# Pooled image patches through attention layers with nested-width expert gating

A Trainium2 kernel in raw Bass, and a series of changes to it. Each change is traced through the code, then its result is given.

The kernel takes the images in groups of `GRP` = 8 and builds a static plan of small ops for each section (`pro`, `loop`, `pen`, `last`); every engine walks the same plan and issues its own part of each op. Image tiles are loaded into the three slots of `xt`, summed over patches into `psums`, spread by GpSimd into `spread_p` under a row mask, and regrouped by matmuls in `planes`. While one group runs its attention and feed-forward ops, the plan interleaves pooling, routing and expert choice for the groups that follow. Four PSUM banks form a ring, `misc_ps`, whose uses are counted by `plan_ring` and guarded by `misc_full` and `misc_free`. Other hand-overs between engines are ordered by counting semaphores such as `pooled`, `masked` and `planes_out`.

## The inputs

The reference program's inputs, by name, type and shape:

~~~text
x: float32 [64, 12, 224, 224]
L0_tok_channel_weights: float32 [12, 192]
L0_attn_Wq: float32 [192, 192]
L0_attn_bq: float32 [192]
L0_attn_Wk: float32 [192, 192]
L0_attn_bk: float32 [192]
L0_attn_Wv: float32 [192, 192]
L0_attn_bv: float32 [192]
L0_ffn_w_router: float32 [4, 192]
L0_ffn_gamma1: float32 [192]
L0_ffn_beta1: float32 [192]
L0_ffn_w1: float32 [1344, 192]
L0_ffn_b1: float32 [1344]
L0_ffn_w2: float32 [384, 960]
L0_ffn_b2: float32 [384]
~~~

## The kernel

This version passes the check below. Parts that the changes do not touch are left out, as marked.

~~~python
from contextlib import ExitStack
import numpy as np
import concourse.bass as bass
from concourse import mybir
ALU = mybir.AluOpType
ACT = mybir.ActivationFunctionType
AX = mybir.AxisListType
F32 = mybir.dt.float32
F16 = mybir.dt.float16
C, SIDE, PATCH = 12, 224, 16
GRID = SIDE // PATCH
T = GRID * GRID
HT = T // 2
D = 192
DC = D // 2
E = 4
CAP = T // 2
H, DH = 12, 16
HID = 4 * D
F1 = HID + 3 * D
NF = HID // 128
Z = 2 * C + 1
ZS = Z + 1
U = E * ZS
GRP = 8
QUAD = 4
PAIR = 2
TILES = 3
PLANES = PAIR * C // TILES
PP = PLANES * GRID
XROW = PATCH * SIDE
NX = 3
NSTACK = 3
KS = 3 * DH
ODD = 64
MISC = 4
ONE = 1
W_LOADS = 15
W12_LOADS = 5
NP = 8
NRES = 5
REPLACED = -1.0
LATE_W1 = 6
M_PARTS = ((0, HID // 2), (HID // 2, HID), (HID, HID + 2 * D), (HID + 2 * D, F1))
CONST = {}
# ... lines 46 to 51 left out
NCONST = _at
def constants():
    c = np.zeros((128, NCONST), np.float32)
    def put(name, a):
        a = np.asarray(a, np.float32)
        at, w = CONST[name]
        c[: a.shape[0], at:at + w] = a.reshape(a.shape[0], w)
    p, q = np.arange(128)[:, None], np.arange(128)[None, :]
    put("ident", p == q)
    plane = np.zeros((PP, TILES, PAIR * C))
    for t in range(TILES):
        for r in range(PP):
            plane[r, t, t * PLANES + r // GRID] = 1
    put("plane", plane)
    put("mask8", p // 16 == q // 16)
# ... lines 67 to 77 left out
    put("emask", d < (D >> (E - 1 - np.arange(E)))[None, None, :])
    put("last", (np.arange(U) % ZS == Z)[None, :])
    put("rowsel", p[:PP] % GRID == np.arange(GRID)[None, :])
    put("half", np.full((128, 16), -0.5))
    return c
PIECES = GRID // 2
ROUNDS = -(-CAP // 8)
AHEAD = 3
SETUP_TILES = 3
FC2 = 6
FC2_SLOTS = (0, 3, 6, 7, 8, 9)
MIX_LAG = 5
def pooling(dg, m, at, more=True, turn=1.2, behind=3.5):
    ops = []
    for t in range(TILES):
        for p in range(PIECES):
            slot = at[PIECES * t + p]
            ops.append((slot, ("pool", dg, m, t, p)))
        ops.append((slot + 1, ("own_row", dg, m, t)))
        if more or TILES * m + t + NX < TILES * GRP // PAIR:
            ops.append((slot + 2, ("fetch", dg, m, t)))
    ops += [(slot + behind, ("planes", dg, m)), (slot + behind + turn, ("tok", dg, m))]
    return ops
def steadily(start, pace):
    return [start + pace * k for k in range(TILES * PIECES)]
def cost(table, ops):
    return sum(table.get(op[0], 0) for op in ops if op[0] != "fc2" or table is TENSOR or op[3] == FC2 - 1)
def evenly(plan, count, first, end, quiet=(0, 0)):
    room = [0 if quiet[0] <= k < quiet[1] else max(cost(TENSOR, plan[k]) - cost(VECTOR, plan[k]), 0.05)
            for k in range(first, end)]
    upto = np.concatenate([[0], np.cumsum(room)])
    want = (np.arange(count) + 0.5) / count * upto[-1]
    where = np.searchsorted(upto, want, side="right") - 1
    return [first + int(k) for k in where]
def rounds(plan, dg, at):
    credit, r = 0, 0
    while r < ROUNDS:
        credit = min(credit + max(cost(TENSOR, plan[at]) - cost(VECTOR, plan[at]), 0.65), 2)
        if credit > 0:
            plan[at].append(("choose", dg, r))
            credit -= VECTOR["choose"]
            r += 1
        at += 1
    return at
def routing(dg, at, wide=0):
    ops = [(at, ("take", dg)), (at + 1, ("norm1_scale", dg))]
    at += wide / 2
    ops += [(at + 3.5, ("norm1", dg)), (at + 4.5, ("norm1_turn", dg)), (at + 5.5, ("norm1_key", dg)),
            (at + 6.5, ("own_image", dg, 0, 0))]
    at += 7.5
    for i in range(GRP):
        if i + 1 < GRP:
            ops.append((at + 1.2 * i, ("own_image", dg, i + 1, 0)))
        ops.append((at + 1.2 * i, ("first_max", dg, i)))
    at += 1.2 * GRP
    ops += [(at, ("shift1", dg)), (at + 1, ("shift1_turn", dg)), (at + 2, ("shift1_key", dg)),
            (at + 3, ("own_image", dg, 0, 1))]
    at += 4
    for i in range(GRP):
        slot = at + i + i // QUAD
        if i + 1 < GRP:
            ops.append((slot, ("own_image", dg, i + 1, 1)))
        ops.append((slot, ("first_exp", dg, i)))
    for q in range(GRP // QUAD):
        for k, name in enumerate(("first_mix", "stream", "stream_turn", "stream_norm")):
            ops.append((at + (QUAD + 1) * (q + 1) - 0.5 + (k + 0.3 if k else 0), (name, dg, q)))
    at += 14
    ops += [(at, ("gate_scale", dg)), (at + 2 + wide / 2, ("gate_logits", dg)), (at + 5 + wide, ("gates", dg)),
            (at + 7 + wide, ("gate_rows", dg)), (at + 7.5 + wide, ("weigh", dg))]
    at += 8 + wide
    return ops, at
def choosing(dg, at):
    return [(at, ("chosen", dg)), (at + 0.5, ("spread", dg))]
def turning(dg, at):
    ops = [(at, ("turn_u", dg, 0)), (at + 0.5, ("turn_u", dg, 1)), (at + 1, ("project", dg, 0)), (at + 1.7, ("stack", dg, 0))]
    return ops + [(at + 1 + 0.5 * i, ("turn_u", dg, i)) for i in range(2, GRP)]
def in_slots(ops):
    return [(int(np.floor(slot)), op) for slot, op in sorted(ops, key=lambda o: o[0])]
def in_order(ops):
    return [op for _, op in sorted(ops, key=lambda o: o[0])]
def prologue():
# ... lines 159 to 171 left out
    late = pooling(1, 1, steadily(end + 29, 0.65))
    front += [(at + 0.5 * ROUNDS + 1.7 + 0.5 * (op[0] == "tok") if op[0] in ("planes", "tok") else slot, op)
              for slot, op in late]
    plan = [in_order(front + turning(0, at + 0.5 * ROUNDS + 3))] + opening(0, False)
    for slot, op in in_slots(pooling(1, AHEAD - 1, steadily(1, 0.24))):
        if op[0] not in ("planes", "tok"):
            plan[min(slot, len(plan) - 1)].append(op)
    return sum(plan, [])
def opening(dg, tail):
    plan = []
    last = GRP - 1
    for i in range(GRP):
        ops = []
        plan.append(ops)
        if i == 5:
            ops.append(("gate8", dg))
        if i == 0:
            ops += [("project", dg, 1), ("stack", dg, 1)]
        if i == 3:
            ops.append(("project", dg, 2))
        ops.append(("hidden", dg, i))
        if tail:
            if i == 0:
                ops.append(("mix", dg - 1, last, H // QUAD - 1))
            if i == 1:
                ops += [("norm_turn", dg - 1, last, half) for half in range(2)]
            if i == 2:
                ops.append(("norm_back", dg - 1, last))
            if 2 <= i < 2 + FC2 // 2:
                ops += [("fc2", dg - 1, last, k) for k in range(2 * (i - 2), 2 * (i - 2) + 2)]
        if i == 1:
            ops.append(("values", dg, 0))
        if 1 <= i < 7:
            ops += [("peak", dg, 0, h) for h in range(2 * (i - 1), 2 * (i - 1) + 2)]
        if i == 5:
            ops.append(("shift", dg, 0, 0))
    ops.append(("shift", dg, 0, 1))
    return plan
RESIDUAL = {(0, 5): 0, (0, 8): 1, (1, 5): 2, (1, 8): 3, (2, 5): 4, (2, 8): 5, (3, 11): 6, (4, 2): 7}
TAKE = 22
VECTOR = {"peak": 0.45, "choose": 1.05, "first_max": 0.52, "take": 0.9, "norm1_scale": 0.9, "norm1": 0.8, "shift1": 1,
          "stream": 0.9, "stream_norm": 1.2, "gate_scale": 0.2, "gate_logits": 1.8, "gates": 2, "gate_rows": 0.4,
          "weigh": 0.6, "chosen": 0.3, "spread": 2.2, "project": 1.3, "norm_turn": 0.65, "fc2": 0.75, "gate8": 1.2, "tok": 0.25}
TENSOR = {"peak": 0.19, "score": 0.19, "mix": 0.65, "fc2": 0.89, "hidden": 2, "project": 1.33, "values": 0.66,
          "residual": 0.66, "norm_turn": 0.4, "norm_back": 0.34, "shift": 0.2, "turn_u": 0.18, "planes": 1, "tok": 0.15,
          "first_max": 0.66, "first_exp": 0.66, "first_mix": 0.7, "stream": 0.25, "stream_turn": 0.2,
          "stream_norm": 0.5, "norm1_turn": 0.2, "norm1_key": 0.35, "shift1_turn": 0.2, "shift1_key": 0.35}
def body(pool_next, with_next):
    plan = []
    for i in range(GRP):
        fill = [[] for h in range(H)]
        if i:
            fill[2] = [("shift", 0, i, 1)] + fill[2]
# ... lines 225 to 235 left out
        if i + 2 < GRP:
            fill[3 if i else 0].append(("stack", 0, i + 2))
        if i + 3 < GRP:
            fill[10] = [("project", 0, i + 3)] + fill[10]
        for h in range(H):
            ops = []
            plan.append(ops)
            if i + 1 < GRP:
                ops.append(("peak", 0, i + 1, h))
            ops.append(("score", 0, i, h))
            ops += fill[h]
            if h in (MIX_LAG, QUAD + MIX_LAG):
                ops.append(("mix", 0, i, h // QUAD - 1))
            if i and h == MIX_LAG - 4:
                ops.append(("mix", 0, i - 1, H // QUAD - 1))
    if not with_next:
        plan.append([("mix", 0, GRP - 1, H // QUAD - 1)])
        plan.append([("norm_turn", 0, GRP - 1, half) for half in range(2)])
        plan.append([("norm_back", 0, GRP - 1)])
        plan.append([("fc2", 0, GRP - 1, k) for k in range(FC2)])
        return sum(plan, [])
    plan += opening(1, True)
    front, at = routing(1, TAKE, 2)
    for slot, op in in_slots(front):
        plan[slot].append(op)
    began = int(at)
    at = rounds(plan, 1, began)
    quiet = (began, at + 4)
    for slot, op in in_slots(choosing(1, at + 2) + turning(1, at + 4.5)):
        plan[slot].append(op)
    pieces = TILES * PIECES
    at = evenly(plan, pieces * (GRP // PAIR - AHEAD), 0, TAKE - 4)
    front = [(2, ("planes", 1, AHEAD - 1)), (4, ("tok", 1, AHEAD - 1))]
    for m in range(AHEAD, GRP // PAIR):
        front += pooling(1, m, at[pieces * (m - AHEAD):], pool_next)
    if pool_next:
        at = evenly(plan, pieces * AHEAD, TAKE + 1, len(plan) - 3, quiet)
        for m in range(AHEAD):
            front += pooling(2, m, at[pieces * m:], behind=5)
    for slot, op in in_slots(front):
        if op[0] in ("planes", "tok") and op[1:] == (2, AHEAD - 1):
            continue
        into = plan[min(slot, len(plan) - 1)]
        peaks_at = [k for k, other in enumerate(into) if other[0] == "peak"]
        into.insert(peaks_at[0] if slot >= H * GRP and peaks_at else len(into), op)
    return sum(plan, [])
def ring_of(op):
    name, key = op[0], op[1:]
    if name == "hidden":
        ks = [("hid", key + (b,)) for b in range(NF // 2)]
        return ks, ks
# ... lines 287 to 292 left out
    if name == "fc2":
        g, i, k = key
        ks = [("B", (g, i))]
        return (ks if k == 0 else []), (ks if k == FC2 - 1 else [])
    if name in ONE_BANK:
        return [(name, key)], [(name, key)]
    return [], []
ONE_BANK = {"planes", "tok", "norm1_turn", "norm1_key", "first_max", "shift1_turn", "shift1_key", "first_exp",
            "first_mix", "stream", "stream_turn", "stream_norm", "gate_rows", "chosen", "turn_u", "residual", "values",
            "shift", "norm_turn", "norm_back"}
def plan_ring(ops):
    place, count, closed_at, open_ = {}, [0] * MISC, [-MISC + s for s in range(MISC)], set()
    for n, op in enumerate(ops):
        opens, closes = ring_of(op)
        for key in opens:
            free = [s for s in range(MISC) if s not in open_]
            slot = min(free, key=lambda s: closed_at[s])
            place[key] = (slot, count[slot])
            count[slot] += 1
# ... lines 312 to 320 left out
LINKS = {"take": 2, "norm1_scale": 2, "norm1": 1, "shift1": 2, "stream": 1, "stream_norm": 2, "gate_logits": 5,
         "gates": 5, "gate_rows": 1, "choose": 2, "weigh": 1, "gate8": 5}
def link_count(op):
    if op[0] == "choose" and op[2] == ROUNDS - 1:
        return 4
    return LINKS.get(op[0], 0)
def bass_vit_tower(nc, x, cw, Wq, bq, Wk, bk, Wv, bv, w_router, gamma, beta, w1, b1, w2, b2, consts, out):
    B = x.shape[0]
    NG = B // GRP
    sections = {"pro": prologue(), "loop": body(True, True), "pen": body(False, True), "last": body(False, False)}
    sections["first"] = []
    rings = {s: plan_ring(ops) for s, ops in sections.items()}
    links = {s: sum(link_count(op) for op in ops) for s, ops in sections.items()}
    ctx = ExitStack()
    with ctx:
        def sb(name, shape, dt=F32):
            return ctx.enter_context(nc.sbuf_tensor(name, shape, dt))
        def sem(name):
            return ctx.enter_context(nc.semaphore(name))
        cst = sb("cst", [128, NCONST])
        def const(name, rows=128):
            at, w = CONST[name]
            return cst[0:rows, at:at + w]
        ident = const("ident")
        xt = sb("xt", [PP, NX, XROW])
        psums = sb("psums", [PP, 2, TILES, GRID])
        spread_p = sb("spread_p", [PP, TILES, GRID, GRID])
        planesT = sb("planesT", [PAIR * C, T])
        tok_raw = sb("tok_raw", [HT, GRP // PAIR, 96])
        wtok = sb("wtok", [HT, 2, GRP, C])
        tmp = sb("tmp", [HT, 2, GRP, 26])
        var = sb("var", [HT, 8, 2 * GRP])
        a_tok = sb("a_tok", [HT, 2, GRP, 32])
        x_tok = sb("x_tok", [HT, 2, GRP, 16])
        aT = sb("aT", [128, T])
        tT = sb("tT", [128, T])
        tm = sb("tm", [128, 2, T])
        nm1 = sb("nm1", [HT, 2, GRP])
        P1 = sb("P1", [HT, QUAD, 2, T])
# ... lines 360 to 374 left out
        UT = sb("UT", [U, GRP, T])
# ... lines 376 to 392 left out
        WR = sb("WR", [128, 148])
        G4 = sb("G4", [128, QUAD, D])
        WI = sb("WI", [2 * C, 48])
        M = sb("M", [U, F1])
        w2T = sb("w2T", [128, NF + 2, D])
        score_ps, peak_ps = (ctx.enter_context(nc.psum_tensor(f"{n_}_ps", [128, 2, 512], F32)) for n_ in ("score", "peak"))
        misc_ps = [ctx.enter_context(nc.psum_tensor(f"misc{b}", [128, 512], F32)) for b in range(MISC)]
        banks = [score_ps[:, 0, :], score_ps[:, 1, :], peak_ps[:, 0, :], peak_ps[:, 1, :]]
        qk_dram = nc.dram_tensor("qk_scratch", (2, 2, 2, 2, DH, H // 2 * T), F16, kind="Internal").ap()
# ... lines 402 to 416 left out
        G = scratch(Z, D)
# ... lines 418 to 429 left out
        RT = sb("RT", [DC, 2, E])
# ... lines 431 to 433 left out
        L = UT[0:DC, :, :].rearrange("p i t -> p (i t)")[:, 3 * 2 * D:3 * 2 * D + 2 * U].rearrange("p (c e z) -> p c e z", c=2, e=E)
# ... lines 435 to 441 left out
        cst_in = sem("cst_in")
        zeroed = sem("zeroed")
        zeroed_dve = sem("zeroed_dve")
        turn_full, turn_free = sem("turn_full"), sem("turn_free")
        su_dve, su_pe, su_act, g_zero = sem("su_dve"), sem("su_pe"), sem("su_act"), sem("g_zero")
        bias_in = sem("bias_in")
        misc_full = [sem(f"misc_full{s}") for s in range(MISC)]
        misc_free = [sem(f"misc_free{s}") for s in range(MISC)]
        peak_full, peak_free = sem("peak_full"), sem("peak_free")
        score_full, score_free = sem("score_full"), sem("score_free")
        mixed, mixed1 = sem("mixed"), sem("mixed1")
        x_in = [sem(f"x_in{s}") for s in range(NX)]
        pooled, masked = sem("pooled"), sem("masked")
        planes_out = sem("planes_out")
        tokens_out = sem("tokens_out")
        dve_pow, gp_pow = sem("dve_pow"), sem("gp_pow")
        a_ready, aT_ready, tT_ready = sem("a_ready"), sem("aT_ready"), sem("tT_ready")
        tm_ready = sem("tm_ready")
        max1 = sem("max1")
        x_ready = sem("x_ready")
        P1_ready = sem("P1_ready")
        uT_ready = sem("uT_ready")
        z_ready, zT_ready = sem("z_ready"), sem("zT_ready")
        gates_in, gates_exp = sem("gates_in"), sem("gates_exp")
        prob_ready, sel_rows, sel_ready = sem("prob_ready"), sem("sel_rows"), sem("sel_ready")
# ... lines 467 to 484 left out
        class At:
            def __init__(self, section, g):
                self.section, self.g = section, g
                self.place, self.per = rings[section]
                before = {"first": [], "pro": [], "loop": ["pro"], "pen": ["pro"], "last": ["pro", "pen"]}[section]
                self.turns = {"first": 0, "pro": 0, "loop": g, "pen": NG - 2, "last": NG - 2}[section]
                self.base = [sum(rings[s][1][k] for s in before) for k in range(MISC)]
                self.loop_per = rings["loop"][1]
                self.link_base = sum(links[s] for s in before)
                self.links = 0
            def uses(self, key):
                slot, k = self.place[key]
                return slot, self.turns * self.loop_per[slot] + self.base[slot] + k
            def link_at(self, k):
                return self.turns * links["loop"] + self.link_base + self.links + k
        def run(eng, steps):
            def walk(section, g):
                at = At(section, g)
                for op in sections[section]:
                    if op[0] in steps:
                        steps[op[0]](at, g + op[1], *op[1:])
                    at.links += link_count(op)
            walk("pro", 0)
            for g in range(NG - 2):
                walk("loop", g)
            walk("pen", NG - 2)
            walk("last", NG - 1)
        def x_tile(G_, t):
            first_plane = (G_ * (GRP // PAIR) + t // TILES) * PAIR * C + (t % TILES) * PLANES
            return x.rearrange("b c (i k) w -> (b c i) (k w)", k=PATCH)[bass.ds(first_plane * GRID, PP), :]
        def settled(eng):
            eng.sem_inc(waited, 1)
        turns = []
        for m in range(3):
            turns.append(([(wa_in[:, m, o, DC * c:DC * c + DC], DC * (2 * c + o), DC, DC)
                           for c in range(2) for o in range(2)], wa_T[:, m, :, :].rearrange("p c e -> p (c e)")))
        turns.append(([(wr_in[:, DC * c:DC * c + DC], E * c, E, DC) for c in range(2)],
                      RT[:, :, :].rearrange("p c e -> p (c e)")))
        turns.append(([(cwc[:, DC * c:DC * c + DC], C * c, C, DC) for c in range(2)],
                      cwcT[:, :, C:2 * C]))
        turns.append(([(Gc[:, DC * c:DC * c + DC], Z * c, Z, DC) for c in range(2)],
                      GcT[:, :, :].rearrange("p c e -> p (c e)")))
        NT = len(turns)
        late_turns = []
        for c in range(2):
            for f0 in range(0, 11, 4):
                fs = range(f0, min(f0 + 4, 11))
                end = min(128 * (fs[-1] + 1), F1)
                late_turns.append(([(w1_in[0:min(128, F1 - 128 * f), f, DC * c:DC * c + DC], 128 * (f - f0),
                                min(128, F1 - 128 * f), DC) for f in fs], w1T[:, c, 128 * f0:end]))
        for f0 in range(0, NF, 2):
            late_turns.append(([(w2_sum[:, o, 128 * f:128 * f + 128], D * (f - f0) + DC * o, DC, 128)
# ... lines 537 to 542 left out
        def _(sp):
# ... lines 544 to 561 left out
            for t in range(NX + 1, NX + SETUP_TILES):
                sp.wait_ge(pooled, t - NX + 1)
                sp.dma_start(xt[:, t % NX, :], x_tile(0, t)).then_inc(x_in[t % NX], 16)
            sp.wait_ge(pooled, TILES * GRP // PAIR - 1)
            sp.dma_start(w1_in[:, 0:10, :], w1[0:1280, :].rearrange("(f p) d -> p f d", p=128)).then_inc(w12_in, 16)
            sp.dma_start(w1_in[0:F1 - 1280, 10, :], w1[1280:F1, :]).then_inc(w12_in, 16)
# ... lines 568 to 573 left out
            def project(at, G_, dg, i):
                n_ = G_ * GRP + i
                sp.wait_ge(hi_ready, 2 * n_ + 2)
                sp.wait_ge(lo_ready, 2 * n_ + 2)
                sp.dma_start(qk_dram[i % 2].rearrange("c m s d (h t) -> (d h) (c m s) t", t=T),
                             qk16[:, :, :, :].rearrange("p c j t -> p (c j) t")).then_inc(qk_out, 16)
# ... lines 580 to 593 left out
            def shift(at, G_, dg, i, part):
                n_ = G_ * GRP + i
                sp.wait_ge(shift_ready, 2 * n_ + part + 1)
                for c in range(2):
                    sp.dma_start(qs[ODD * c + KS:ODD * c + KS + 1, i % NSTACK, 3 * part:3 * part + 3, :],
                                 shiftT[3 * c:3 * c + 3, part, :]).then_inc(shift_in[part], 16)
            def fc2(at, G_, dg, i, k):
                if k == FC2 - 1:
                    n_ = G_ * GRP + i
                    sp.wait_ge(fin_ready, n_ + 1 + ONE)
                    sp.dma_start(out[bass.ds(n_, 1)].rearrange("a (h p) d -> p (a h) d", p=HT),
                                 fin[:, i % 2, :, :]).then_inc(out_done[i % 2], 16)
# ... lines 606 to 609 left out
        def _(pe):
# ... lines 611 to 648 left out
            pe.matmul(banks[1][:, 0:128], const("rep13", 13), A_rep[:, :, :].rearrange("p a b -> p (a b)"),
                      start=True, stop=True).then_inc(su_pe, 1)
            pe.matmul(banks[2][:, 128:276], const("rep25", Z), S_rep[:, :], start=True, stop=True) \
                .then_inc(su_pe, 1)
# ... lines 653 to 658 left out
            def ring(at, *key):
                slot, k = at.uses(key)
                pe.wait_ge(misc_free[slot], k)
                return misc_ps[slot], misc_full[slot]
            def fuse(at, G_, dg, part):
                if part < 2:
                    if part == 0:
# ... lines 666 to 682 left out
                mm.then_inc(su_pe, 1)
            def planes(at, G_, dg, m):
                ps, full = ring(at, "planes", (dg, m))
                pe.wait_ge(masked, 4 * G_ + m + 1)
                for t in range(TILES):
                    mm = pe.matmul(ps[0:PAIR * C, 0:T],
                                   const("plane", PP)[:, PAIR * C * t:PAIR * C * t + PAIR * C],
                                   spread_p[:, t, :, :].rearrange("p a b -> p (a b)"),
                                   start=(t == 0), stop=(t == TILES - 1))
                mm.then_inc(full, 1)
# ... lines 693 to 699 left out
            def turn_x(at, key, ready, n_):
                ps, full = ring(at, *key)
                pe.wait_ge(ready, n_)
                for h in range(2):
                    mm = pe.transpose(ps[:, HT * h:HT * h + HT], x_tok[:, h, :, :], ident[0:HT, 0:HT])
                mm.then_inc(full, 1)
            def norm1_turn(at, G_, dg):
                turn_x(at, ("norm1_turn", (dg,)), a_ready, G_ + 1)
            def norm1_key(at, G_, dg):
                ps, full = ring(at, "norm1_key", (dg,))
                pe.wait_ge(aT_ready, 2 * G_ + 1)
                pe.matmul(ps[:, 0:T], Abd[:, 0, :], aT[:, :], start=True, stop=True).then_inc(full, 1)
            def first_max(at, G_, dg, i):
                ps, full = ring(at, "first_max", (dg, i))
# ... lines 714 to 718 left out
            def shift1_turn(at, G_, dg):
                turn_x(at, ("shift1_turn", (dg,)), x_ready, G_ + 1)
            def shift1_key(at, G_, dg):
                ps, full = ring(at, "shift1_key", (dg,))
                pe.wait_ge(aT_ready, 2 * G_ + 2)
                pe.matmul(ps[:, 0:T], Abd[:, 1, :], xT[:, :], start=True, stop=True).then_inc(full, 1)
            def first_exp(at, G_, dg, i):
                ps, full = ring(at, "first_exp", (dg, i))
# ... lines 727 to 740 left out
            def stream(at, G_, dg, q):
                ps, full = ring(at, "stream", (dg, q))
                pe.wait_ge(uT_ready, 2 * G_ + q + 1)
                for h in range(2):
                    mm = pe.transpose(ps[0:HT, 128 * h:128 * h + 128], uT[:, HT * h:HT * h + HT], ident)
                mm.then_inc(full, 1)
# ... lines 747 to 760 left out
            def gate_rows(at, G_, dg):
                ps, full = ring(at, "gate_rows", (dg,))
                pe.wait_ge(prob_ready, G_ + 1)
                for h in range(2):
                    mm = pe.transpose(ps[0:GRP * E, HT * h:HT * h + HT], prob[:, h, :], ident[0:HT, 0:HT])
                mm.then_inc(full, 1)
# ... lines 767 to 781 left out
            def residual(at, G_, dg, i):
                ps, full = ring(at, "residual", (dg, i))
                for h in range(2):
                    mm = pe.matmul(ps[0:HT, D * h:D * h + D], zT[:, i // QUAD, HT * h:HT * h + HT],
                                   G4[:, i % QUAD, :], start=True, stop=True)
                mm.then_inc(full, 1)
# ... lines 788 to 810 left out
            def values(at, G_, dg, i):
                ps, full = ring(at, "values", (dg, i))
                for h in range(2):
                    mm = pe.matmul(ps[0:HT, D * h:D * h + D], UT[:, i, HT * h:HT * h + HT],
                                   M[:, HID + 2 * D:F1], start=True, stop=True)
                mm.then_inc(full, 1)
# ... lines 817 to 829 left out
            def shift(at, G_, dg, i, part):
                ps, full = ring(at, "shift", (dg, i, part))
                pe.wait_ge(peaks_ready, 2 * (GRP * G_ + i) + part + 1)
                for q in range(2):
                    mm = pe.transpose(ps[0:6, HT * q:HT * q + HT], peaks[:, part, q, :, :], ident[0:HT, 0:HT])
                mm.then_inc(full, 1)
# ... lines 836 to 896 left out
        def _(act):
            act.dma_start(xt[:, 0, :], x_tile(0, 0)).then_inc(x_in[0], 16)
            act.wait_ge(w_in, 16 * W_LOADS)
            for t in range(1, NX):
                act.dma_start(xt[:, t, :], x_tile(0, t)).then_inc(x_in[t], 16)
            act.wait_ge(pooled, 1)
            act.dma_start(xt[:, 0, :], x_tile(0, NX)).then_inc(x_in[0], 16)
            for n_, (parts, dst) in enumerate(turns):
                if n_ == NT - 1:
# ... lines 906 to 914 left out
                act.copy(dst, src).then_inc(turn_free, 1)
            def fuse(at, G_, dg, part):
                if part < 2:
                    for n_ in range(LATE_W1 * part, LATE_W1 if part == 0 else len(late_turns)):
                        parts, dst = late_turns[n_]
                        act.wait_ge(late_full, n_ + 1)
# ... lines 921 to 926 left out
                        dst = dst.rearrange("u (m c d h) -> u m c d h", m=2, c=2, d=DH)
                        src = src.rearrange("u (m h c d) -> u m c d h", m=2, c=2, d=DH)
                        act.copy(dst[:, 0], src[:, 0])
                        dst, src = dst[:, 1], src[:, 1]
                    last = act.copy(dst, src)
                last.then_inc(su_act, 1)
            def ring(at, *key):
                slot, k = at.uses(key)
                act.wait_ge(misc_full[slot], k + 1)
                return misc_ps[slot], misc_free[slot]
            def fetch(at, G_, dg, m, t):
                n_ = TILES * m + t
                act.wait_ge(pooled, 12 * G_ + n_ + 1)
                over, n_ = divmod(n_ + NX, TILES * GRP // PAIR)
                act.dma_start(xt[:, n_ % NX, :], x_tile(G_ + over, n_)).then_inc(x_in[n_ % NX], 16)
            def planes(at, G_, dg, m):
                ps, free = ring(at, "planes", (dg, m))
                evac(planesT[:, :], ps[0:PAIR * C, 0:T], free, planes_out, 4 * G_ + m + 1)
            def evac(dst, src, free, ready, n_):
                act.copy(dst, src).then_inc(ready, 1)
                act.wait_ge(ready, n_)
                act.sem_inc(free, 1)
            def norm1_turn(at, G_, dg):
                ps, free = ring(at, "norm1_turn", (dg,))
                evac(aT[:, :], ps[:, 0:T], free, aT_ready, 2 * G_ + 1)
            def norm1_key(at, G_, dg):
                ps, free = ring(at, "norm1_key", (dg,))
                evac(tT[:, :], ps[:, 0:T], free, tT_ready, 2 * G_ + 1)
            def shift1_turn(at, G_, dg):
                ps, free = ring(at, "shift1_turn", (dg,))
                evac(xT[:, :], ps[:, 0:T], free, aT_ready, 2 * G_ + 2)
            def shift1_key(at, G_, dg):
                ps, free = ring(at, "shift1_key", (dg,))
                act.wait_ge(tm_ready, 2 * GRP * G_ + GRP)
                evac(tT[:, :], ps[:, 0:T], free, tT_ready, 2 * G_ + 2)
# ... lines 962 to 973 left out
            def stream_turn(at, G_, dg, q):
                ps, free = ring(at, "stream_turn", (dg, q))
                evac(zT[:, q, :], ps[:, 0:T], free, zT_ready, 2 * G_ + q + 1)
            def gate_exp(at, G_, dg):
                act.wait_ge(gates_in, G_ + 1)
                act.activation(soft[:, 1, :], soft[:, 0, :], ACT.Exp).then_inc(gates_exp, 1)
            def residual(at, G_, dg, i):
                ps, free = ring(at, "residual", (dg, i))
                act.wait_ge(fin_ready, GRP * G_ + max(i - NRES + 1, 0) + ONE)
                for h in range(2):
                    last = act.activation(resid[:, i % NRES, h, :], ps[0:HT, D * h:D * h + D], ACT.Identity,
# ... lines 985 to 988 left out
            def values(at, G_, dg, i):
                ps, free = ring(at, "values", (dg, i))
                evac(vals[:, i % 2, :, :, 0:DH], ps[0:HT, 0:2 * D].rearrange("p (a h d) -> p a h d", a=2, d=DH),
                     free, vals_ready, GRP * G_ + i + 1)
            def turn_u(at, G_, dg, i):
                ps, free = ring(at, "turn_u", (dg, i))
                evac(UT[:, i, :], ps[0:U, 0:T], free, UT_ready, GRP * G_ + i + 1)
            def hidden(at, G_, dg, i):
                for b in range(NF // 2):
                    ps, free = ring(at, "hid", (dg, i, b))
                    act.activation(hid[:, i, 2 * b:2 * b + 2, :].rearrange("p a b -> p (a b)"),
                                   ps[:, 0:2 * T], ACT.Gelu).then_inc(free, 1)
# ... lines 1001 to 1008 left out
            def shift(at, G_, dg, i, part):
                n_ = GRP * G_ + i
                ps, free = ring(at, "shift", (dg, i, part))
                act.wait_ge(shift_in[part], 32 * n_ + ONE)
                evac(shiftT[:, part, :], ps[0:6, 0:T], free, shift_ready, 2 * n_ + part + 1)
# ... lines 1014 to 1021 left out
            def mix(at, G_, dg, i, c):
                n_ = 3 * (GRP * G_ + i) + c
                slot, k = at.uses(("O", (dg, i, c)))
                act.wait_ge(mixed, QUAD * (n_ + 1))
                act.sem_inc(misc_full[slot], 1)
                act.wait_ge(on_ready, 2 * (GRP * G_ + i) + ONE)
                evac(oT[:, c, :], misc_ps[slot][:, 0:T], misc_free[slot], oT_ready, n_ + 1)
            def norm_back(at, G_, dg, i):
                n_ = GRP * G_ + i
                ps, free = ring(at, "norm_back", (dg, i))
                act.wait_ge(gated, n_ + ONE)
                evac(onT[0:DC, :, :].rearrange("p a b -> p (a b)"), ps[0:DC, 0:2 * T], free, onT_ready, n_ + 1)
            run(act, {"fuse": fuse, "fetch": fetch, "planes": planes, "norm1_turn": norm1_turn,
                      "norm1_key": norm1_key, "shift1_turn": shift1_turn, "shift1_key": shift1_key,
                      "first_exp": first_exp, "first_mix": first_mix, "stream_turn": stream_turn,
                      "gate_logits": gate_exp, "turn_u": turn_u, "residual": residual, "values": values,
                      "hidden": hidden, "project": project, "shift": shift, "score": score, "mix": mix,
                      "norm_back": norm_back})
        @block.vector
        def _(dve):
            def ring(at, *key):
                slot, k_ = at.uses(key)
                dve.wait_ge(misc_full[slot], k_ + 1)
                return misc_ps[slot], misc_free[slot]
            state = [0]
            def chain(at, ins):
                state[0] += 1
                ins.then_inc(link, 1)
                dve.wait_ge(link, at.link_at(state[0]))
            def linked(op, count):
                assert state[0] == count, (op, state[0])
                state[0] = 0
            def pool(at, G_, dg, m, t, p):
                n_ = TILES * m + t
                if p == 0:
                    dve.wait_ge(x_in[n_ % NX], 16 * (TILES * (GRP // PAIR) // NX * G_ + n_ // NX + 1))
                    dve.wait_ge(masked, 4 * G_ + max(m - 1, 0))
                v = xt[:, n_ % NX, :].rearrange("p (k j w) -> p j k w", k=PATCH, w=PATCH)
                last = dve.tensor_reduce(psums[:, m % 2, t, 2 * p:2 * p + 2], v[:, 2 * p:2 * p + 2, :, :],
                                         AX.XY, ALU.add)
                if p == PIECES - 1:
                    last.then_inc(pooled, 1)
            def fuse(at, G_, dg, part):
                if part == 0:
                    dve.wait_ge(w12_in, 16 * W12_LOADS)
                    dve.tensor_tensor(w2_sum, w2_in[:, 0:2, :], w2_in[:, 2:4, :], ALU.add).then_inc(su_dve, 1)
                    dve.tensor_tensor(b2_in[:, 2, :], b2_in[:, 0, :], b2_in[:, 1, :], ALU.add).then_inc(su_dve, 1)
            def tok(at, G_, dg, m):
                ps, free = ring(at, "tok", (dg, m))
                dve.tensor_copy(tok_raw[:, m, :], ps[0:HT, 0:96]).then_inc(free, 1)
            def take(at, G_, dg):
                slot, k_ = at.uses(("tok", (dg, GRP // PAIR - 1)))
                dve.wait_ge(misc_free[slot], k_ + 1)
                v = tok_raw[:, :, :].rearrange("p m (h w x) -> p m h w x", h=2, w=2)
# ... lines 1076 to 1097 left out
            def first_max(at, G_, dg, i):
                ps, free = ring(at, "first_max", (dg, i))
                dve.tensor_reduce(nm1[:, :, i], ps[0:HT, 0:2 * T].rearrange("p (h k) -> p h k", h=2),
                                  AX.X, ALU.max, negate=True).then_inc(free, 1)
            def shift1(at, G_, dg):
                slot, k_ = at.uses(("first_max", (dg, GRP - 1)))
# ... lines 1104 to 1140 left out
            def wide(a):
                return a.unsqueeze(2).broadcast_to([HT, 2 * GRP, E])
            s0, s1, s2 = (soft[:, k_, :].rearrange("p (n e) -> p n e", e=E) for k_ in range(3))
            def gate_scale(at, G_, dg):
                dve.tensor_scalar(var[:, 1, :], var[:, 3, :], 1e-5, None, ALU.add).then_inc(dve_pow, 1)
# ... lines 1146 to 1168 left out
            def gate_rows(at, G_, dg):
                ps, free = ring(at, "gate_rows", (dg,))
                chain(at, dve.tensor_copy(rows[:, :], ps[0:GRP * E, 0:T]))
                dve.sem_inc(free, 1)
                linked("gate_rows", 1)
# ... lines 1174 to 1184 left out
            def weigh(at, G_, dg):
                chain(at, dve.tensor_tensor(zs[:, :, 0:Z], z_tok[:, :, :, 0:Z].rearrange("p h i c -> p (h i) c"),
                                            var[:, 7, :].unsqueeze(2).broadcast_to([HT, 2 * GRP, Z]), ALU.mult))
                linked("weigh", 1)
            def chosen(at, G_, dg):
                ps, free = ring(at, "chosen", (dg,))
                dve.tensor_copy(sel[:, :, :].rearrange("p h w -> p (h w)"), ps[0:HT, 0:64]).then_inc(sel_ready, 1)
                dve.wait_ge(sel_ready, G_ + 1)
                dve.sem_inc(free, 1)
# ... lines 1194 to 1224 left out
            def peak(at, G_, dg, i, h):
# ... lines 1226 to 1229 left out
                dve.tensor_reduce(peaks[:, h // 6, :, :, h % 6 // 2].rearrange("p q s -> p s q"),
                                  peak_ps[0:HT, :, 0:2 * T].rearrange("p s (q k) -> p s q k", q=2),
                                  AX.X, ALU.max, negate=True).then_inc(peak_free, 1)
                if h % 6 == 4:
                    dve.wait_ge(peak_free, n_ + ONE)
# ... lines 1235 to 1276 left out
            def done(ins):
                nonlocal k
                k += 1
                ins.then_inc(zeroed_dve, 1)
                dve.wait_ge(zeroed_dve, k)
# ... lines 1282 to 1309 left out
            last.then_inc(su_dve, 1)
            for p in range(PIECES):
                pool(first, 0, 0, 0, 2, p)
            dve.wait_ge(su_pe, 9)
            done(dve.tensor_tensor(Abd[:, 0, :], banks[1][:, 0:128], const("mask8"), ALU.mult))
# ... lines 1315 to 1320 left out
            dve.tensor_copy(WI[:, 24:48], ident[0:24, 0:24]).then_inc(su_dve, 1)
            run(dve, {"fuse": fuse, "pool": pool, "tok": tok, "take": take, "norm1_scale": norm1_scale, "norm1": norm1,
                      "first_max": first_max, "shift1": shift1, "stream": stream, "stream_norm": stream_norm,
                      "gate_scale": gate_scale, "gate_logits": gate_logits, "gates": gates,
                      "gate_rows": gate_rows, "weigh": weigh, "choose": choose, "chosen": chosen, "spread": spread,
                      "gate8": gates8, "project": project, "peak": peak, "norm_turn": norm_turn, "fc2": fc2})
        @block.gpsimd
        def _(pool_e):
            gp = pool_e
            gp.memset(G, 0.0).then_inc(g_zero, 1)
            gp.memset(ks[ODD // 2:ODD, :, :, :], 1.0)
            gp.memset(ks[ODD + ODD // 2:2 * ODD, :, :, :], 1.0).then_inc(zeroed, 1)
            gp.wait_ge(zeroed, 1)
            gp.wait_ge(cst_in, 16)
            def own_row(at, G_, dg, m, t):
                if t == 0:
                    gp.wait_ge(planes_out, 4 * G_ + m)
                gp.wait_ge(pooled, 12 * G_ + TILES * m + t + 1)
                last = gp.tensor_tensor(
                    spread_p[:, t, :, :],
                    psums[:, m % 2, t, :].unsqueeze(1).broadcast_to([PP, GRID, GRID]),
                    const("rowsel", PP).unsqueeze(2).broadcast_to([PP, GRID, GRID]), ALU.mult)
                if t == TILES - 1:
                    last.then_inc(masked, 1)
            def rsqrt(G_, n_):
                gp.wait_ge(dve_pow, 3 * G_ + n_)
                gp.tensor_tensor(var[:, 2, :], var[:, 1, :], const("half", HT), ALU.pow).then_inc(gp_pow, 1)
            def norm1_scale(at, G_, dg):
                rsqrt(G_, 1)
            def gate_scale(at, G_, dg):
                rsqrt(G_, 2)
            def gate_logits(at, G_, dg):
                rsqrt(G_, 3)
            def own_image(at, G_, dg, i, second):
                if i == 0:
                    gp.wait_ge(tT_ready, 2 * G_ + second + 1)
                if i >= 2:
                    slot, k_ = at.uses((("first_max", "first_exp")[second], (dg, i - 2)))
                    gp.wait_ge(misc_full[slot], k_ + 1)
                settled(gp)
                gp.tensor_scalar(tm[:, i % 2, :], tT[:, :], const("col8")[:, i:i + 1], 1.0, ALU.mult, ALU.mult) \
                    .then_inc(tm_ready, 1)
            def fc2(at, G_, dg, i, k_):
                if k_ == FC2 - 1:
                    n_ = GRP * G_ + i
                    gp.wait_ge(gated, n_ + 1 + ONE)
                    gp.wait_ge(resid_ready, n_ + 1)
                    gp.tensor_tensor(fin[:, i % 2, :, :], fin[:, i % 2, :, :], resid[:, i % NRES, :, :], ALU.add) \
                        .then_inc(fin_ready, 1)
            run(gp, {"own_row": own_row, "norm1_scale": norm1_scale, "gate_scale": gate_scale,
                     "gate_logits": gate_logits, "own_image": own_image, "fc2": fc2})
_INS = ["x", "L0_tok_channel_weights", "L0_attn_Wq", "L0_attn_bq", "L0_attn_Wk", "L0_attn_bk", "L0_attn_Wv",
        "L0_attn_bv", "L0_ffn_w_router", "L0_ffn_gamma1", "L0_ffn_beta1", "L0_ffn_w1", "L0_ffn_b1",
        "L0_ffn_w2", "L0_ffn_b2"]
def kernel(**inputs):
# ... lines 1376 to 1379 left out
    for name in _INS:
        a = np.ascontiguousarray(inputs[name])
        arrays[f"in_{name}_dram"] = a
        args.append(nc.dram_tensor(f"in_{name}_dram", a.shape, mybir.dt.from_np(a.dtype), kind="ExternalInput").ap())
    arrays["in_consts_dram"] = constants()
    args.append(nc.dram_tensor("in_consts_dram", (128, NCONST), F32, kind="ExternalInput").ap())
    shape = (inputs["x"].shape[0], T, D)
    args.append(nc.dram_tensor("out_0_dram", shape, F32, kind="ExternalOutput").ap())
# ... lines 1388 to 1391 left out
~~~

## The check

Each version is built for the chip and then run in the instruction-level simulator with its race detector on. The run must end, and the outputs must be finite and agree with the reference within bounds. A version can fail by a data race (a PSUM bank conflict among them), a semaphore race, a deadlock, NaN or inf, wrong values, a read of memory that it has not written, or a refusal by the build. The simulator fills memory that was never written with NaN and refuses most reads of bytes that still belong to an earlier tile.

## Change 1, to the kernel above

~~~diff
--- before.py
+++ after.py
@@ -87,15 +87,22 @@
 FC2 = 6
 FC2_SLOTS = (0, 3, 6, 7, 8, 9)
 MIX_LAG = 5
-def pooling(dg, m, at, more=True, turn=1.2, behind=3.5):
+def pooling(dg, m, at, more=True, turn=1.2, behind=3.5, split=False):
     ops = []
     for t in range(TILES):
-        for p in range(PIECES):
-            slot = at[PIECES * t + p]
-            ops.append((slot, ("pool", dg, m, t, p)))
+        if split and t == SPLIT:
+            first, until = at[PIECES] + 0.5, at[2 * PIECES - 1] + 1
+            for j in range(GRID):
+                slot = first + (until - first) * j / GRID
+                ops.append((slot, ("window", dg, m, t, j)))
+        else:
+            for p in range(PIECES):
+                slot = at[PIECES * (t - (split and t > SPLIT)) + p]
+                ops.append((slot, ("pool", dg, m, t, p)))
         ops.append((slot + 1, ("own_row", dg, m, t)))
         if more or TILES * m + t + NX < TILES * GRP // PAIR:
             ops.append((slot + 2, ("fetch", dg, m, t)))
+    slot = max(slot, until) if split else slot
     ops += [(slot + behind, ("planes", dg, m)), (slot + behind + turn, ("tok", dg, m))]
     return ops
 def steadily(start, pace):
@@ -209,6 +216,7 @@
     return plan
 RESIDUAL = {(0, 5): 0, (0, 8): 1, (1, 5): 2, (1, 8): 3, (2, 5): 4, (2, 8): 5, (3, 11): 6, (4, 2): 7}
 TAKE = 22
+SPLIT = 1
 VECTOR = {"peak": 0.45, "choose": 1.05, "first_max": 0.52, "take": 0.9, "norm1_scale": 0.9, "norm1": 0.8, "shift1": 1,
           "stream": 0.9, "stream_norm": 1.2, "gate_scale": 0.2, "gate_logits": 1.8, "gates": 2, "gate_rows": 0.4,
           "weigh": 0.6, "chosen": 0.3, "spread": 2.2, "project": 1.3, "norm_turn": 0.65, "fc2": 0.75, "gate8": 1.2, "tok": 0.25}
@@ -263,15 +271,15 @@
     quiet = (began, at + 4)
     for slot, op in in_slots(choosing(1, at + 2) + turning(1, at + 4.5)):
         plan[slot].append(op)
-    pieces = TILES * PIECES
+    pieces = (TILES - 1) * PIECES
     at = evenly(plan, pieces * (GRP // PAIR - AHEAD), 0, TAKE - 4)
     front = [(2, ("planes", 1, AHEAD - 1)), (4, ("tok", 1, AHEAD - 1))]
     for m in range(AHEAD, GRP // PAIR):
-        front += pooling(1, m, at[pieces * (m - AHEAD):], pool_next)
+        front += pooling(1, m, at[pieces * (m - AHEAD):], pool_next, split=True)
     if pool_next:
         at = evenly(plan, pieces * AHEAD, TAKE + 1, len(plan) - 3, quiet)
         for m in range(AHEAD):
-            front += pooling(2, m, at[pieces * m:], behind=5)
+            front += pooling(2, m, at[pieces * m:], behind=5, split=True)
     for slot, op in in_slots(front):
         if op[0] in ("planes", "tok") and op[1:] == (2, AHEAD - 1):
             continue
@@ -344,6 +352,7 @@
         ident = const("ident")
         xt = sb("xt", [PP, NX, XROW])
         psums = sb("psums", [PP, 2, TILES, GRID])
+        spent = sb("spent", [PP, PATCH, PATCH])
         spread_p = sb("spread_p", [PP, TILES, GRID, GRID])
         planesT = sb("planesT", [PAIR * C, T])
         tok_raw = sb("tok_raw", [HT, GRP // PAIR, 96])
@@ -451,7 +460,7 @@
         score_full, score_free = sem("score_full"), sem("score_free")
         mixed, mixed1 = sem("mixed"), sem("mixed1")
         x_in = [sem(f"x_in{s}") for s in range(NX)]
-        pooled, masked = sem("pooled"), sem("masked")
+        pooled, pooled_act, masked = sem("pooled"), sem("pooled_act"), sem("masked")
         planes_out = sem("planes_out")
         tokens_out = sem("tokens_out")
         dve_pow, gp_pow = sem("dve_pow"), sem("gp_pow")
@@ -512,6 +521,16 @@
         def x_tile(G_, t):
             first_plane = (G_ * (GRP // PAIR) + t // TILES) * PAIR * C + (t % TILES) * PLANES
             return x.rearrange("b c (i k) w -> (b c i) (k w)", k=PATCH)[bass.ds(first_plane * GRID, PP), :]
+        def windowed(G_, n_):
+            return n_ % TILES == SPLIT and (G_ > 1 or (G_ == 1 and n_ >= TILES * AHEAD))
+        def done_by(act_too, G_, n_):
+            per = TILES * GRP // PAIR
+            return sum(windowed(*divmod(k, per)) == act_too for k in range(per * G_ + n_ + 1))
+        def wait_pooled(eng, G_, n_):
+            if windowed(G_, n_):
+                eng.wait_ge(pooled_act, done_by(True, G_, n_))
+            else:
+                eng.wait_ge(pooled, done_by(False, G_, n_))
         def settled(eng):
             eng.sem_inc(waited, 1)
         turns = []
@@ -936,9 +955,19 @@
                 return misc_ps[slot], misc_free[slot]
             def fetch(at, G_, dg, m, t):
                 n_ = TILES * m + t
-                act.wait_ge(pooled, 12 * G_ + n_ + 1)
+                wait_pooled(act, G_, n_)
                 over, n_ = divmod(n_ + NX, TILES * GRP // PAIR)
                 act.dma_start(xt[:, n_ % NX, :], x_tile(G_ + over, n_)).then_inc(x_in[n_ % NX], 16)
+            def window(at, G_, dg, m, t, j):
+                n_ = TILES * m + t
+                if j == 0:
+                    act.wait_ge(x_in[n_ % NX], 16 * (TILES * (GRP // PAIR) // NX * G_ + n_ // NX + 1))
+                    act.wait_ge(masked, 4 * G_ + max(m - 1, 0))
+                v = xt[:, n_ % NX, :].rearrange("p (k j w) -> p j k w", k=PATCH, w=PATCH)
+                last = act.activation(spent[:, :, :], v[:, j, :, :], ACT.Identity,
+                                      accum_out=psums[:, m % 2, t, j:j + 1])
+                if j == GRID - 1:
+                    last.then_inc(pooled_act, 1)
             def planes(at, G_, dg, m):
                 ps, free = ring(at, "planes", (dg, m))
                 evac(planesT[:, :], ps[0:PAIR * C, 0:T], free, planes_out, 4 * G_ + m + 1)
@@ -1031,7 +1060,7 @@
                 ps, free = ring(at, "norm_back", (dg, i))
                 act.wait_ge(gated, n_ + ONE)
                 evac(onT[0:DC, :, :].rearrange("p a b -> p (a b)"), ps[0:DC, 0:2 * T], free, onT_ready, n_ + 1)
-            run(act, {"fuse": fuse, "fetch": fetch, "planes": planes, "norm1_turn": norm1_turn,
+            run(act, {"fuse": fuse, "window": window, "fetch": fetch, "planes": planes, "norm1_turn": norm1_turn,
                       "norm1_key": norm1_key, "shift1_turn": shift1_turn, "shift1_key": shift1_key,
                       "first_exp": first_exp, "first_mix": first_mix, "stream_turn": stream_turn,
                       "gate_logits": gate_exp, "turn_u": turn_u, "residual": residual, "values": values,
@@ -1335,7 +1364,7 @@
             def own_row(at, G_, dg, m, t):
                 if t == 0:
                     gp.wait_ge(planes_out, 4 * G_ + m)
-                gp.wait_ge(pooled, 12 * G_ + TILES * m + t + 1)
+                wait_pooled(gp, G_, TILES * m + t)
                 last = gp.tensor_tensor(
                     spread_p[:, t, :, :],
                     psums[:, m % 2, t, :].unsqueeze(1).broadcast_to([PP, GRID, GRID]),
~~~

The change moves pooling of the middle tile in steady state from `pool` to a ScalarE `window` op, which sums each window through `accum_out` and counts on `pooled_act`. Two things are to be checked: whether successive activations writing the single `spent` buffer are ordered against each other, and whether the `own_row` that increments `masked` is issued after the other two tiles' `own_row`.

`spent` holds 16 x 16 floats per partition, and all 14 `window` ops of a tile pass the same `spent[:, :, :]` as output. Both waits stand under `if j == 0:`, and the one increment, on `pooled_act`, hangs on `j == GRID - 1`. For `m` = 3 the entries of `at` lie in slots 0 to 17. With `at[7]` and `at[13]` d slots apart, the windows fill d + 1 slots, so up to d = 12 two of them share a slot and follow each other with no wait between. A larger d would need eight entries in slots 0 to 4, whose printed `peak` and `score` weigh the minimum 0.05, against 0.58 with a `mix`.

The Trainium skill's "ScalarE: Activation LUTs" states that back-to-back activations overlap, so the two writes race on `spent`. The diff never reads `spent`, so a chip's sums would not suffer.

Tile 1's `own_row` sorts 0.96 - d/14 slots behind tile 2's, which carries `masked`. This second fault exposes `spread_p`, but `planes` stands at `at[13] + 4.5`, behind the windows.

Verdict: it fails with a data race.

Result: the version failed with a data race.

~~~text
RaceCondition: Single-core race (core 0)
WRITE(spent) without proper synchronization with prior op WRITE(spent) which is Activation instruction #127, but this WRITE is only synchronized with Activation instructions through #125.
Prior Instruction I-13658 : ACT Activation wait:S[masked]>=6 out=[dt.float32@spent_set:[[256, 112], [1, 256]], dt.float32@psums_set+56:[[84, 112], [1, 1]]] in=[dt.float32@xt_set+3584:[[10752, 112], [224, 16], [1, 16]], 0, 1, 0] func=ActivationFunctionType.Identity 
Current Instruction I-13659 : ACT Activation out=[dt.float32@spent_set:[[256, 112], [1, 256]], dt.float32@psums_set+57:[[84, 112], [1, 1]]] in=[dt.float32@xt_set+3600:[[10752, 112], [224, 16], [1, 16]], 0, 1, 0] func=ActivationFunctionType.Identity 
~~~

## Change 2, to the kernel above

~~~diff
--- before.py
+++ after.py
@@ -87,15 +87,22 @@
 FC2 = 6
 FC2_SLOTS = (0, 3, 6, 7, 8, 9)
 MIX_LAG = 5
-def pooling(dg, m, at, more=True, turn=1.2, behind=3.5):
+def pooling(dg, m, at, more=True, turn=1.2, behind=3.5, split=False):
     ops = []
     for t in range(TILES):
-        for p in range(PIECES):
-            slot = at[PIECES * t + p]
-            ops.append((slot, ("pool", dg, m, t, p)))
+        if split and t == SPLIT:
+            first, until = at[PIECES] + 0.5, at[2 * PIECES - 1] + 1
+            for j in range(GRID):
+                slot = first + (until - first) * j / GRID
+                ops.append((slot, ("window", dg, m, t, j)))
+        else:
+            for p in range(PIECES):
+                slot = at[PIECES * (t - (split and t > SPLIT)) + p]
+                ops.append((slot, ("pool", dg, m, t, p)))
         ops.append((slot + 1, ("own_row", dg, m, t)))
         if more or TILES * m + t + NX < TILES * GRP // PAIR:
             ops.append((slot + 2, ("fetch", dg, m, t)))
+    slot = max(slot, until) if split else slot
     ops += [(slot + behind, ("planes", dg, m)), (slot + behind + turn, ("tok", dg, m))]
     return ops
 def steadily(start, pace):
@@ -209,6 +216,7 @@
     return plan
 RESIDUAL = {(0, 5): 0, (0, 8): 1, (1, 5): 2, (1, 8): 3, (2, 5): 4, (2, 8): 5, (3, 11): 6, (4, 2): 7}
 TAKE = 22
+SPLIT = 1
 VECTOR = {"peak": 0.45, "choose": 1.05, "first_max": 0.52, "take": 0.9, "norm1_scale": 0.9, "norm1": 0.8, "shift1": 1,
           "stream": 0.9, "stream_norm": 1.2, "gate_scale": 0.2, "gate_logits": 1.8, "gates": 2, "gate_rows": 0.4,
           "weigh": 0.6, "chosen": 0.3, "spread": 2.2, "project": 1.3, "norm_turn": 0.65, "fc2": 0.75, "gate8": 1.2, "tok": 0.25}
@@ -263,15 +271,15 @@
     quiet = (began, at + 4)
     for slot, op in in_slots(choosing(1, at + 2) + turning(1, at + 4.5)):
         plan[slot].append(op)
-    pieces = TILES * PIECES
+    pieces = (TILES - 1) * PIECES
     at = evenly(plan, pieces * (GRP // PAIR - AHEAD), 0, TAKE - 4)
     front = [(2, ("planes", 1, AHEAD - 1)), (4, ("tok", 1, AHEAD - 1))]
     for m in range(AHEAD, GRP // PAIR):
-        front += pooling(1, m, at[pieces * (m - AHEAD):], pool_next)
+        front += pooling(1, m, at[pieces * (m - AHEAD):], pool_next, split=True)
     if pool_next:
         at = evenly(plan, pieces * AHEAD, TAKE + 1, len(plan) - 3, quiet)
         for m in range(AHEAD):
-            front += pooling(2, m, at[pieces * m:], behind=5)
+            front += pooling(2, m, at[pieces * m:], behind=5, split=True)
     for slot, op in in_slots(front):
         if op[0] in ("planes", "tok") and op[1:] == (2, AHEAD - 1):
             continue
@@ -344,6 +352,7 @@
         ident = const("ident")
         xt = sb("xt", [PP, NX, XROW])
         psums = sb("psums", [PP, 2, TILES, GRID])
+        spent = sb("spent", [PP, GRID, PATCH, PATCH])
         spread_p = sb("spread_p", [PP, TILES, GRID, GRID])
         planesT = sb("planesT", [PAIR * C, T])
         tok_raw = sb("tok_raw", [HT, GRP // PAIR, 96])
@@ -451,7 +460,7 @@
         score_full, score_free = sem("score_full"), sem("score_free")
         mixed, mixed1 = sem("mixed"), sem("mixed1")
         x_in = [sem(f"x_in{s}") for s in range(NX)]
-        pooled, masked = sem("pooled"), sem("masked")
+        pooled, pooled_act, masked = sem("pooled"), sem("pooled_act"), sem("masked")
         planes_out = sem("planes_out")
         tokens_out = sem("tokens_out")
         dve_pow, gp_pow = sem("dve_pow"), sem("gp_pow")
@@ -512,6 +521,16 @@
         def x_tile(G_, t):
             first_plane = (G_ * (GRP // PAIR) + t // TILES) * PAIR * C + (t % TILES) * PLANES
             return x.rearrange("b c (i k) w -> (b c i) (k w)", k=PATCH)[bass.ds(first_plane * GRID, PP), :]
+        def windowed(G_, n_):
+            return n_ % TILES == SPLIT and (G_ > 1 or (G_ == 1 and n_ >= TILES * AHEAD))
+        def done_by(act_too, G_, n_):
+            per = TILES * GRP // PAIR
+            return sum(windowed(*divmod(k, per)) == act_too for k in range(per * G_ + n_ + 1))
+        def wait_pooled(eng, G_, n_):
+            if windowed(G_, n_):
+                eng.wait_ge(pooled_act, done_by(True, G_, n_))
+            else:
+                eng.wait_ge(pooled, done_by(False, G_, n_))
         def settled(eng):
             eng.sem_inc(waited, 1)
         turns = []
@@ -936,9 +955,20 @@
                 return misc_ps[slot], misc_free[slot]
             def fetch(at, G_, dg, m, t):
                 n_ = TILES * m + t
-                act.wait_ge(pooled, 12 * G_ + n_ + 1)
+                wait_pooled(act, G_, n_)
                 over, n_ = divmod(n_ + NX, TILES * GRP // PAIR)
                 act.dma_start(xt[:, n_ % NX, :], x_tile(G_ + over, n_)).then_inc(x_in[n_ % NX], 16)
+            def window(at, G_, dg, m, t, j):
+                n_ = TILES * m + t
+                if j == 0:
+                    act.wait_ge(x_in[n_ % NX], 16 * (TILES * (GRP // PAIR) // NX * G_ + n_ // NX + 1))
+                    act.wait_ge(masked, 4 * G_ + max(m - 1, 0))
+                    act.wait_ge(pooled_act, done_by(True, G_, n_) - 1)
+                v = xt[:, n_ % NX, :].rearrange("p (k j w) -> p j k w", k=PATCH, w=PATCH)
+                last = act.activation(spent[:, j, :, :], v[:, j, :, :], ACT.Identity,
+                                      accum_out=psums[:, m % 2, t, j:j + 1])
+                if j == GRID - 1:
+                    last.then_inc(pooled_act, 1)
             def planes(at, G_, dg, m):
                 ps, free = ring(at, "planes", (dg, m))
                 evac(planesT[:, :], ps[0:PAIR * C, 0:T], free, planes_out, 4 * G_ + m + 1)
@@ -1031,7 +1061,7 @@
                 ps, free = ring(at, "norm_back", (dg, i))
                 act.wait_ge(gated, n_ + ONE)
                 evac(onT[0:DC, :, :].rearrange("p a b -> p (a b)"), ps[0:DC, 0:2 * T], free, onT_ready, n_ + 1)
-            run(act, {"fuse": fuse, "fetch": fetch, "planes": planes, "norm1_turn": norm1_turn,
+            run(act, {"fuse": fuse, "window": window, "fetch": fetch, "planes": planes, "norm1_turn": norm1_turn,
                       "norm1_key": norm1_key, "shift1_turn": shift1_turn, "shift1_key": shift1_key,
                       "first_exp": first_exp, "first_mix": first_mix, "stream_turn": stream_turn,
                       "gate_logits": gate_exp, "turn_u": turn_u, "residual": residual, "values": values,
@@ -1335,7 +1365,7 @@
             def own_row(at, G_, dg, m, t):
                 if t == 0:
                     gp.wait_ge(planes_out, 4 * G_ + m)
-                gp.wait_ge(pooled, 12 * G_ + TILES * m + t + 1)
+                wait_pooled(gp, G_, TILES * m + t)
                 last = gp.tensor_tensor(
                     spread_p[:, t, :, :],
                     psums[:, m % 2, t, :].unsqueeze(1).broadcast_to([PP, GRID, GRID]),
~~~

The change moves pooling of the middle tile in steady state to a ScalarE `window` op, with one `spent` plane per window and a wait on `pooled_act` before reuse. Two things are to be checked: whether all three `own_row` writes to `spread_p` are covered when `masked` is incremented, and whether that wait orders each write to `spent` after the previous tile's.

Only tile 2's `own_row`, at `at[13] + 1`, increments `masked`. Tile 1's loop leaves `slot` at `at[7]` + 0.5 + (d + 0.5) * 13/14, with d = `at[13]` - `at[7]`, so its `own_row` lies 0.96 - d/14 later. For `m` = 3 all entries lie in slots 0 to 17; d = 14 would need eight of the 14 in slots 0 to 3, whose printed ops weigh the minimum 0.05, against 0.58 with a `mix`. `in_slots` therefore puts tile 1 last. `planes` on TensorE waits for `masked` and reads `spread_p[:, 1]` while GpSimd's write of it may still be unfinished: a data race, and stale sums on a chip.

Each window has its own `spent[:, j, :, :]`. The wait value `done_by(True, G_, n_) - 1` counts every earlier windowed tile, incremented at its last window, and the Trainium skill's PSUM page calls ScalarE's queue strict FIFO. Reuse of `spent` is ordered.

A last entry in slot 17 also puts `tok` at 22.7, behind the `take` that waits for it; `planes`, at 21.5, reads first.

Verdict: it fails with a data race.

Result: the version failed with a data race.

~~~text
RaceCondition: Single-core race (core 0)
READ(spread_p) without proper synchronization with prior op WRITE(spread_p) which is Pool instruction #51, but this READ is only synchronized with Pool instructions through #50.
Prior Instruction I-24352 :  PL TensorTensor wait:S[pooled_act]>=1 out=[dt.float32@spread_p_set+196:[[588, 112], [1, 196]]] in=[dt.float32@psums_set+56:[[84, 112], [0, 14], [1, 14]], dt.float32@cst_set+1032:[[1062, 112], [1, 14], [0, 14]]] op=AluOpType.mult 
Current Instruction I-2152 :  PE Matmult out=[dt.float32@misc0_set:[[512, 24], [1, 196]]] in=[dt.float32@spread_p_set+196:[[588, 112], [1, 196]], dt.float32@cst_set+152:[[1062, 112], [1, 24]]] start_tensor_calc=False stop_tensor_calc=False tile_size=(128, 32) tile_position=(0, 0) 
~~~

## Change 3, to the kernel above

~~~diff
--- before.py
+++ after.py
@@ -87,15 +87,23 @@
 FC2 = 6
 FC2_SLOTS = (0, 3, 6, 7, 8, 9)
 MIX_LAG = 5
-def pooling(dg, m, at, more=True, turn=1.2, behind=3.5):
-    ops = []
+def pooling(dg, m, at, more=True, turn=1.2, behind=3, split=False):
+    ops, row = [], 0
     for t in range(TILES):
-        for p in range(PIECES):
-            slot = at[PIECES * t + p]
-            ops.append((slot, ("pool", dg, m, t, p)))
-        ops.append((slot + 1, ("own_row", dg, m, t)))
+        if split and t == SPLIT:
+            first, until = at[PIECES] + 0.5, at[2 * PIECES - 1] + 0.4
+            for j in range(GRID):
+                slot = first + (until - first) * j / GRID
+                ops.append((slot, ("window", dg, m, t, j)))
+        else:
+            for p in range(PIECES):
+                slot = at[PIECES * (t - (split and t > SPLIT)) + p]
+                ops.append((slot, ("pool", dg, m, t, p)))
+        row = max(slot + 1, row + 0.1)
+        ops.append((row, ("own_row", dg, m, t)))
         if more or TILES * m + t + NX < TILES * GRP // PAIR:
             ops.append((slot + 2, ("fetch", dg, m, t)))
+    slot = max(slot, until) if split else slot
     ops += [(slot + behind, ("planes", dg, m)), (slot + behind + turn, ("tok", dg, m))]
     return ops
 def steadily(start, pace):
@@ -209,6 +217,7 @@
     return plan
 RESIDUAL = {(0, 5): 0, (0, 8): 1, (1, 5): 2, (1, 8): 3, (2, 5): 4, (2, 8): 5, (3, 11): 6, (4, 2): 7}
 TAKE = 22
+SPLIT = 1
 VECTOR = {"peak": 0.45, "choose": 1.05, "first_max": 0.52, "take": 0.9, "norm1_scale": 0.9, "norm1": 0.8, "shift1": 1,
           "stream": 0.9, "stream_norm": 1.2, "gate_scale": 0.2, "gate_logits": 1.8, "gates": 2, "gate_rows": 0.4,
           "weigh": 0.6, "chosen": 0.3, "spread": 2.2, "project": 1.3, "norm_turn": 0.65, "fc2": 0.75, "gate8": 1.2, "tok": 0.25}
@@ -263,15 +272,15 @@
     quiet = (began, at + 4)
     for slot, op in in_slots(choosing(1, at + 2) + turning(1, at + 4.5)):
         plan[slot].append(op)
-    pieces = TILES * PIECES
+    pieces = (TILES - 1) * PIECES
     at = evenly(plan, pieces * (GRP // PAIR - AHEAD), 0, TAKE - 4)
     front = [(2, ("planes", 1, AHEAD - 1)), (4, ("tok", 1, AHEAD - 1))]
     for m in range(AHEAD, GRP // PAIR):
-        front += pooling(1, m, at[pieces * (m - AHEAD):], pool_next)
+        front += pooling(1, m, at[pieces * (m - AHEAD):], pool_next, split=True)
     if pool_next:
         at = evenly(plan, pieces * AHEAD, TAKE + 1, len(plan) - 3, quiet)
         for m in range(AHEAD):
-            front += pooling(2, m, at[pieces * m:], behind=5)
+            front += pooling(2, m, at[pieces * m:], behind=5, split=True)
     for slot, op in in_slots(front):
         if op[0] in ("planes", "tok") and op[1:] == (2, AHEAD - 1):
             continue
@@ -344,6 +353,7 @@
         ident = const("ident")
         xt = sb("xt", [PP, NX, XROW])
         psums = sb("psums", [PP, 2, TILES, GRID])
+        spent = sb("spent", [PP, GRID, PATCH, PATCH])
         spread_p = sb("spread_p", [PP, TILES, GRID, GRID])
         planesT = sb("planesT", [PAIR * C, T])
         tok_raw = sb("tok_raw", [HT, GRP // PAIR, 96])
@@ -451,7 +461,7 @@
         score_full, score_free = sem("score_full"), sem("score_free")
         mixed, mixed1 = sem("mixed"), sem("mixed1")
         x_in = [sem(f"x_in{s}") for s in range(NX)]
-        pooled, masked = sem("pooled"), sem("masked")
+        pooled, pooled_act, masked = sem("pooled"), sem("pooled_act"), sem("masked")
         planes_out = sem("planes_out")
         tokens_out = sem("tokens_out")
         dve_pow, gp_pow = sem("dve_pow"), sem("gp_pow")
@@ -512,6 +522,16 @@
         def x_tile(G_, t):
             first_plane = (G_ * (GRP // PAIR) + t // TILES) * PAIR * C + (t % TILES) * PLANES
             return x.rearrange("b c (i k) w -> (b c i) (k w)", k=PATCH)[bass.ds(first_plane * GRID, PP), :]
+        def windowed(G_, n_):
+            return n_ % TILES == SPLIT and (G_ > 1 or (G_ == 1 and n_ >= TILES * AHEAD))
+        def done_by(act_too, G_, n_):
+            per = TILES * GRP // PAIR
+            return sum(windowed(*divmod(k, per)) == act_too for k in range(per * G_ + n_ + 1))
+        def wait_pooled(eng, G_, n_):
+            if windowed(G_, n_):
+                eng.wait_ge(pooled_act, done_by(True, G_, n_))
+            else:
+                eng.wait_ge(pooled, done_by(False, G_, n_))
         def settled(eng):
             eng.sem_inc(waited, 1)
         turns = []
@@ -936,9 +956,20 @@
                 return misc_ps[slot], misc_free[slot]
             def fetch(at, G_, dg, m, t):
                 n_ = TILES * m + t
-                act.wait_ge(pooled, 12 * G_ + n_ + 1)
+                wait_pooled(act, G_, n_)
                 over, n_ = divmod(n_ + NX, TILES * GRP // PAIR)
                 act.dma_start(xt[:, n_ % NX, :], x_tile(G_ + over, n_)).then_inc(x_in[n_ % NX], 16)
+            def window(at, G_, dg, m, t, j):
+                n_ = TILES * m + t
+                if j == 0:
+                    act.wait_ge(x_in[n_ % NX], 16 * (TILES * (GRP // PAIR) // NX * G_ + n_ // NX + 1))
+                    act.wait_ge(masked, 4 * G_ + max(m - 1, 0))
+                    act.wait_ge(pooled_act, done_by(True, G_, n_) - 1)
+                v = xt[:, n_ % NX, :].rearrange("p (k j w) -> p j k w", k=PATCH, w=PATCH)
+                last = act.activation(spent[:, j, :, :], v[:, j, :, :], ACT.Identity,
+                                      accum_out=psums[:, m % 2, t, j:j + 1])
+                if j == GRID - 1:
+                    last.then_inc(pooled_act, 1)
             def planes(at, G_, dg, m):
                 ps, free = ring(at, "planes", (dg, m))
                 evac(planesT[:, :], ps[0:PAIR * C, 0:T], free, planes_out, 4 * G_ + m + 1)
@@ -1031,7 +1062,7 @@
                 ps, free = ring(at, "norm_back", (dg, i))
                 act.wait_ge(gated, n_ + ONE)
                 evac(onT[0:DC, :, :].rearrange("p a b -> p (a b)"), ps[0:DC, 0:2 * T], free, onT_ready, n_ + 1)
-            run(act, {"fuse": fuse, "fetch": fetch, "planes": planes, "norm1_turn": norm1_turn,
+            run(act, {"fuse": fuse, "window": window, "fetch": fetch, "planes": planes, "norm1_turn": norm1_turn,
                       "norm1_key": norm1_key, "shift1_turn": shift1_turn, "shift1_key": shift1_key,
                       "first_exp": first_exp, "first_mix": first_mix, "stream_turn": stream_turn,
                       "gate_logits": gate_exp, "turn_u": turn_u, "residual": residual, "values": values,
@@ -1335,7 +1366,7 @@
             def own_row(at, G_, dg, m, t):
                 if t == 0:
                     gp.wait_ge(planes_out, 4 * G_ + m)
-                gp.wait_ge(pooled, 12 * G_ + TILES * m + t + 1)
+                wait_pooled(gp, G_, TILES * m + t)
                 last = gp.tensor_tensor(
                     spread_p[:, t, :, :],
                     psums[:, m % 2, t, :].unsqueeze(1).broadcast_to([PP, GRID, GRID]),
~~~

The change moves steady-state pooling of the middle tile to a ScalarE `window` op, places `own_row` ops by a running `row`, and lowers the default `behind` to 3. Two things are to be checked: whether `planes` falls in ScalarE's order after every `window` it depends on, and whether the `own_row` incrementing `masked` always comes last of its three.

The windows stand between `at[7] + 0.5` and `at[13] + 0.4`, so none exceeds `at[13]` + 0.5. `slot = max(slot, until)` gives `at[13]` + 0.4, and `planes` stands 3 slots later, or 5 for the group after next. `in_slots` sorts by exact slot and the insertion into `plan` keeps that order, so ScalarE issues the windows before the `planes` copy that depends on them. For `(2, AHEAD - 1)` that copy moves to slot 2 of the following section. On VectorE, `tok` for `m` = 3 has `at[13]` of at most 17, hence 17 + 0.4 + 3 + 1.2 = 21.6: slot 21, ahead of `take` in slot 22, which waits for it.

`row = max(slot + 1, row + 0.1)` grows by at least 0.1 per tile, so tile 2's `own_row` sorts last whatever `at` holds. The Trainium skill's GPSIMD page says each core finishes its share of one instruction before the next, and an instruction completes when all eight cores are done. `masked` thus covers all three writes to `spread_p`, tile 1's behind its `pooled_act` wait included.

Verdict: it passes the check.

Result: the version passed the check.
